# A change to a kernel

A Trainium2 kernel in raw Bass. Each change is traced through the code before it is run; then its result is given, and at the end why.

## The inputs

The reference program's inputs, by name, type and shape:

~~~text
x: float32 [1250, 128]
src: int32 [20000]
dst: int32 [20000]
edge_attr_50: float32 [20000, 50]
edge_weight: float32 [20000]
L0_gnn_f_w0: float32 [50, 128]
L0_gnn_f_b0: float32 [128]
L0_gnn_f_w1: float32 [128, 128]
L0_gnn_f_b1: float32 [128]
L0_gnn_f_w2: float32 [128, 128]
L0_gnn_f_b2: float32 [128]
L0_gnn_f_w3: float32 [128, 128]
L0_gnn_f_b3: float32 [128]
L0_gnn_lin1_w: float32 [128, 128]
L0_gnn_lin2_w: float32 [128, 128]
L0_gnn_lin2_b: float32 [128]
L0_gnn_lin_w: float32 [128, 128]
L0_gnn_lin_b: float32 [128]
~~~

## The kernel

This version passes the check below. Parts that the changes do not touch are left out, as marked.

~~~python
from contextlib import ExitStack
import concourse.bass as bass
from concourse import mybir
NODES, EDGES, FEAT, EDGE_FEAT = 1250, 20000, 128, 50
CUTOFF = 10.0
PI = 3.141592653589793
LN_EPS = 1e-5
TILE = 125
TILES = EDGES // TILE
TILES_PER_GROUP = 4
GROUP = TILE * TILES_PER_GROUP
GROUPS = EDGES // GROUP
PAIRS = GROUPS // 2
PAIR_TILES = 2 * TILES_PER_GROUP
ROWS = 128
NODE_CHUNKS = -(-NODES // ROWS)
NODES_PAD = NODE_CHUNKS * ROWS
FULL_CHUNKS = NODES // ROWS
REST = NODES - FULL_CHUNKS * ROWS
WINDOW = 64
MAX_PASSES = -(-NODES // WINDOW)
LAST_WINDOW = 2 * WINDOW
AGG_COLS = NODES + LAST_WINDOW
ODD_BASE = 64
RAW_GROUPS = 2
LN_STEPS = 8
GATHER_SLOTS = 8
TURN_PAIRS = 4
TURNS = PAIRS // TURN_PAIRS
LAST_TURN = TURNS - 1
LOAD_TURNS = PAIRS // 2
PICK_TILE = TILES_PER_GROUP - 1
FIRST_PICK = 3
PICKS = PAIRS - 1 - FIRST_PICK
def gathers_of(g):
    return TILES_PER_GROUP - (g % 2 and FIRST_PICK <= g // 2 < PAIRS - 1)
def uses_through(k):
    return k // TURN_PAIRS + (k % TURN_PAIRS > 0)
def gnn_layer(nc, lin1_xT, x_nodes, srcT, edge_tables, picked_src, dst_groups, edge_attrT, w_mlp, w_node, biases, row_b3, out):
    fp32 = mybir.dt.float32
    int32 = mybir.dt.int32
    bf16 = mybir.dt.bfloat16
    fp16 = mybir.dt.float16
    ALU = mybir.AluOpType
    ACT = mybir.ActivationFunctionType
    AX_X = mybir.AxisListType.X
    GELU = ACT.Gelu_apprx_tanh
    with ExitStack() as ctx:
        def sb(name, shape, dt=fp32):
            return ctx.enter_context(nc.sbuf_tensor(name, shape, dt))
        def sem(name):
            return ctx.enter_context(nc.semaphore(name))
        lin1_xT_sb = sb("lin1_xT_sb", [FEAT, FEAT + NODES_PAD])
        w_mlp_sb = sb("w_mlp_sb", [FEAT, 4, FEAT])
        w_node_sb = sb("w_node_sb", [FEAT, 2, FEAT])
        biases_sb = sb("biases_sb", [FEAT, 5])
        row_b3_sb = sb("row_b3_sb", [TILE, FEAT])
        xT_biased = sb("xT_biased", [FEAT, NODES_PAD])
        x_redo = sb("x_redo", [FEAT, LAST_WINDOW])
        xf_sb = sb("xf_sb", [ROWS, NODE_CHUNKS, FEAT])
        xf_dram = nc.dram_tensor("xf_dram", [NODES, FEAT], fp32, kind="Internal").ap()
        tables = sb("tables", [ROWS, 2, TILES], int32)
        dst_f = sb("dst_f", [TILE, TILES])
        dst_rel = sb("dst_rel", [TILE, TILES])
        clamped = sb("clamped", [TILE, TILES])
        cosine = sb("cosine", [TILE, TILES])
        inside = sb("inside", [TILE, TILES])
        not_above = sb("not_above", [TILE, TILES])
        half_cos = sb("half_cos", [TILE, TILES])
        cut = sb("cut", [TILE, TILES])
        half_pi = sb("half_pi", [TILE, 1])
        act_scratch = sb("act_scratch", [TILE, 2])
        dstg_i = sb("dstg_i", [GROUPS, GROUP], int32)
        dstg_f = sb("dstg_f", [GROUPS, GROUP])
        lo_hi = sb("lo_hi", [GROUPS, 2])
        ident = sb("ident", [ROWS, ROWS])
        ones = sb("ones", [GROUPS, ROWS])
        diag = sb("diag", [GROUPS, 2, GROUPS])
        iota_i = sb("iota_i", [ROWS, MAX_PASSES * WINDOW], int32)
        iota_f = sb("iota_f", [ROWS, MAX_PASSES * WINDOW])
        lo_row = sb("lo_row", [1, GROUPS])
        last_lo = sb("last_lo", [ROWS, 1])
        last_hi = sb("last_hi", [1, 1])
        last_span = sb("last_span", [1, 1])
        spans = sb("spans", [1, GROUPS])
        max_span = sb("max_span", [1, 1])
        pass_needed = sb("pass_needed", [1, MAX_PASSES])
# ... lines 88 to 104 left out
        messages = sb("messages", [TILE, 4, TILES_PER_GROUP, FEAT])
        hit = sb("hit", [TILE, PAIR_TILES, WINDOW])
        onehot = sb("onehot", [TILE, 2, PAIR_TILES, WINDOW])
        hit_last = sb("hit_last", [TILE, PAIR_TILES, LAST_WINDOW])
        onehot_last = sb("onehot_last", [TILE, PAIR_TILES, LAST_WINDOW])
        aggT = sb("aggT", [FEAT, AGG_COLS])
        picked_i = sb("picked_i", [1, PICKS * TILE], int32)
# ... lines 112 to 117 left out
        nodeT = sb("nodeT", [FEAT, NODES_PAD])
        redoT = sb("redoT", [FEAT, LAST_WINDOW])
        stats = sb("stats", [ROWS, NODE_CHUNKS + 1, 6])
        mean_var = sb("mean_var", [ROWS, NODE_CHUNKS + 1, 2])
# ... lines 122 to 125 left out
        normed = sb("normed", [ROWS, NODE_CHUNKS, FEAT])
        normed_redo = sb("normed_redo", [LAST_WINDOW, FEAT])
        def bank(name):
            return ctx.enter_context(nc.psum_tensor(name, [128, 512], fp32))
# ... lines 130 to 139 left out
        out_bank = (ps23[1], ps_pick, ps1[0][:, 2 * FEAT:4 * FEAT])
        redo_bank = ps1[1][:, 0:LAST_WINDOW]
        out_redo = ps23[0][0:LAST_WINDOW, 0:FEAT]
        columns_bank = ps_agg[0:TILE, LAST_WINDOW:LAST_WINDOW + WINDOW]
        cut_from = LAST_WINDOW + WINDOW
        cut_bank = ps_agg[0:TILE, cut_from:cut_from + TILES]
        last_columns = ps_agg[0:TILE, cut_from + TILES:cut_from + TILES + LAST_WINDOW]
        def out_rows_of(c):
            k = c // 4
            return out_bank[k][:, (c - 4 * k) * FEAT:(c - 4 * k + 1) * FEAT]
# ... lines 150 to 170 left out
        edge_loaded = [sem(f"edge_loaded_{s}") for s in range(2)]
        loads_drained = sem("loads_drained")
        raw_landed = [sem(f"raw_landed_{g}") for g in range(RAW_GROUPS)]
        raw_turned = sem("raw_turned")
# ... lines 175 to 178 left out
        xf_stored = sem("xf_stored")
        out_stored = sem("out_stored")
        consts_ready = sem("consts_ready")
        diag_ready = sem("diag_ready")
# ... lines 183 to 201 left out
        scatter_done = sem("scatter_done")
        agg_added = sem("agg_added")
        last_landed = [sem(f"last_landed_{t}") for t in range(TILES_PER_GROUP)]
        last_message = sem("last_message")
        columns_copied = sem("columns_copied")
        copies_begun = sem("copies_begun")
        raw_used = sem("raw_used")
        gather_landed = [sem(f"gather_landed_{s}") for s in range(GATHER_SLOTS)]
        x_biased = sem("x_biased")
        pass_closed = sem("pass_closed")
        redo_normed = sem("redo_normed")
        stats_seen = sem("stats_seen")
        node2_done = sem("node2_done")
        node_gelu_done = sem("node_gelu_done")
        node3_done = sem("node3_done")
        ln_step = sem("ln_step")
        var_done = sem("var_done")
        std_done = sem("std_done")
        shift_done = sem("shift_done")
        normed_done = [sem(f"normed_done_{k}") for k in range(3)]
        message_credit = GATHER_SLOTS
        agg_credit = 2
        bias4_credit = 2
        close_credit = 3
        block = ctx.enter_context(nc.Block())
        @block.sync
        def _(sp):
            def load_edges(pair, slot):
                for b in range(2):
                    sp.dma_start(edge_in[b * ODD_BASE:b * ODD_BASE + EDGE_FEAT, slot, :],
                                 edge_attrT[bass.ds(pair, 1), b, :, :].rearrange("o f e -> (o f) e"))\
                        .then_inc(edge_loaded[slot], 16)
            sp.dma_start(src_idx[:, :], srcT).then_inc(src_loaded, 16)
            sp.dma_start(lin1_xT_sb[:, 0:x_split], lin1_xT[:, 0:x_split]).then_inc(x_first_loaded, 16)
            sp.dma_start(lin1_xT_sb[:, x_split:FEAT + NODES], lin1_xT[:, x_split:FEAT + NODES])\
                .then_inc(x_second_loaded, 16)
            sp.dma_start(tables[:, :, :], edge_tables).then_inc(tables_loaded, 16)
            load_edges(0, 0)
            load_edges(1, 1)
            xf_rows = xf_dram[0:FULL_CHUNKS * ROWS, :].rearrange("(c p) f -> p c f", p=ROWS)
            for k, (c0, c1) in enumerate(chunk_cuts):
                sp.wait_ge(xf_copied, k + 1)
                full = min(c1, FULL_CHUNKS)
                sp.dma_start(xf_rows[:, c0:full, :], xf_sb[:, c0:full, :]).then_inc(xf_stored, 16)
            sp.dma_start(xf_dram[FULL_CHUNKS * ROWS:NODES, :], xf_sb[0:REST, FULL_CHUNKS, :]).then_inc(xf_stored, 16)
            sp.wait_ge(passes_ready, 1)
            passes = sp.value_load(passes_i[0:1, 0:1], min_val=1, max_val=MAX_PASSES)
            sp.wait_ge(last_base_ready, 1)
            out_rows = out[0:FULL_CHUNKS * ROWS, :].rearrange("(c p) f -> p c f", p=ROWS)
            with sp.Fori(0, passes) as r:
                redo_row = sp.value_load(redo_col[0:1, bass.ds(r, 1)], min_val=0, max_val=NODES - LAST_WINDOW)
                with sp.Fori(0, LOAD_TURNS) as j:
                    next_even = sp.snap((j * 2 + 2) % PAIRS)
                    next_odd = sp.snap((j * 2 + 3) % PAIRS)
                    sp.wait_ge(l1_done, r * GROUPS + j * 4 + 2)
                    load_edges(next_even, 0)
                    sp.wait_ge(l1_done, r * GROUPS + j * 4 + 4)
                    load_edges(next_odd, 1)
                for k, (c0, c1) in enumerate(pieces):
                    sp.wait_ge(normed_done[k], r + 1)
                    full = min(c1, FULL_CHUNKS)
                    sp.dma_start(out_rows[:, c0:full, :], normed[:, c0:full, :]).then_inc(out_stored, 16)
                sp.dma_start(out[FULL_CHUNKS * ROWS:NODES, :], normed[0:REST, FULL_CHUNKS, :]).then_inc(out_stored, 16)
                sp.wait_ge(redo_normed, r + 1)
                sp.wait_ge(out_stored, r * 80 + 64)
                sp.sem_inc(pass_closed, 1)
                sp.dma_start(out[bass.ds(redo_row, LAST_WINDOW), :], normed_redo[:, :]).then_inc(out_stored, 16)
            for q in range(2):
                sp.wait_ge(edge_loaded[q], passes * (32 * LOAD_TURNS) + 32)
                sp.sem_inc(loads_drained, 1)
            sp.wait_ge(out_stored, passes * 80)
            sp.sem_inc(loads_drained, 1)
        @block.gpsimd
        def _(pool):
            nc.gpsimd.iota(iota_i[:, :], pattern=[[1, MAX_PASSES * WINDOW]], base=0, channel_multiplier=0)\
                .then_inc(consts_ready, 1)
            nc.gpsimd.memset(ones[:, :], 1.0).then_inc(consts_ready, 1)
            nc.gpsimd.memset(ident[:, :], 0.0).then_inc(consts_ready, 1)
            nc.gpsimd.iota(node_ids_i[:, :], pattern=[[ROWS, NODE_CHUNKS]], base=0, channel_multiplier=1)\
                .then_inc(consts_ready, 1)
            pool.wait_ge(consts_ready, 4)
            nc.gpsimd.affine_select(out=ident[:, :], in_=ident[:, :], compare_op=ALU.not_equal, fill=1.0,
                                    base=0, pattern=[[-1, ROWS]], channel_multiplier=1).then_inc(consts_ready, 1)
            pool.wait_ge(src_loaded, 16)
            for g in range(RAW_GROUPS):
                for t in range(TILES_PER_GROUP):
                    tile = g * TILES_PER_GROUP + t
                    nc.gpsimd.indirect_dma_start(
                        out=raw_x[:, g, t, :], out_offset=None, in_=x_nodes[:, :],
                        in_offset=bass.IndirectOffsetOnAxis(ap=src_idx[:, tile:tile + 1], axis=0),
                    ).then_inc(raw_landed[g], 16)
            pool.wait_ge(passes_ready, 1)
            passes = pool.value_load(passes_i[0:1, 0:1], min_val=1, max_val=MAX_PASSES)
            pool.wait_ge(xf_stored, 64)
            with pool.Fori(0, passes) as r:
                for g in range(RAW_GROUPS, GROUPS):
                    b = g % GATHER_SLOTS
                    ahead = g - (GATHER_SLOTS - 1) - (GATHER_SLOTS if g // 2 == TURN_PAIRS else 0)
                    pool.wait_ge(message_done, r * GROUPS + (message_credit + ahead))
                    pool.sem_inc(group_begun, 1)
                    for t in range(gathers_of(g)):
                        tile = g * TILES_PER_GROUP + t
                        nc.gpsimd.indirect_dma_start(
                            out=gathered[0:TILE, b, t, :], out_offset=None, in_=xf_dram[:, :],
                            in_offset=bass.IndirectOffsetOnAxis(ap=src_idx[0:TILE, tile:tile + 1], axis=0),
                        ).then_inc(gather_landed[b] if g < GROUPS - 1 else last_landed[t], 16)
        @block.scalar
        def _(act):
            act.dma_start(dstg_i[:, :], dst_groups).then_inc(groups_loaded, 16)
            act.dma_start(w_mlp_sb[:, :, :], w_mlp).then_inc(w_loaded, 16)
            act.dma_start(biases_sb[:, :], biases).then_inc(w_loaded, 16)
            act.dma_start(row_b3_sb[:, :], row_b3.to_broadcast((TILE, FEAT))).then_inc(w_loaded, 16)
            act.dma_start(picked_i[:, :], picked_src).then_inc(picked_loaded, 16)
            act.wait_ge(clamped_ready, 2)
            nc.scalar.activation(cosine[:, :], clamped[:, :], ACT.Sin, bias=half_pi[:, 0:1],
                                 scale=-PI / CUTOFF).then_inc(cosine_ready, 1)
            for k, (c0, c1) in enumerate(chunk_cuts):
                act.wait_ge(xf_product, k + 1)
                nc.scalar.activation(xf_sb[:, c0:c1, :], xf_bank[k][:, 0:(c1 - c0) * FEAT]
                                     .rearrange("p (c f) -> p c f", f=FEAT), ACT.Copy).then_inc(xf_copied, 1)
            nc.scalar.activation(act_scratch[:, 0:1], half_pi[:, 0:1], GELU)
            act.dma_start(w_node_sb[:, :, :], w_node).then_inc(late_loaded, 16)
            def gelu(out_ap, in_ap, layer, done):
                if layer is None:
                    nc.scalar.activation(out_ap, in_ap, GELU).then_inc(done, 1)
                else:
                    nc.scalar.activation(out_ap, in_ap, GELU, bias=biases_sb[:, layer:layer + 1]).then_inc(done, 1)
            act.wait_ge(w_loaded, 48)
            def gelu1(before, p, b):
                act.wait_ge(l1_done, before * (2 * TURN_PAIRS) + (2 * p + b + 1))
                gelu(h1[:, b, :], ps1[b][:, 0:GROUP], 0, act1_done)
            def gelu2(before, p, b):
                act.wait_ge(l2_done, before * (2 * TURN_PAIRS) + (2 * p + b + 1))
                gelu(h2[:, b, :], ps23[b][:, 0:GROUP], 1, act2_done)
            def gelu3(before, p, b):
                act.wait_ge(l3_done, before * (2 * TURN_PAIRS) + (2 * p + b + 1))
                gelu(h3[:, b, :], ps23[b][:, 0:GROUP], 2, act3_done)
            def gelu4(before, p, b):
                act.wait_ge(bias4_done, before * (2 * TURN_PAIRS) + (2 * p + b + bias4_credit + 1))
                slot = (2 * p + b) % 4
                gelu(h4[:, slot, :, :], pre4[:, slot, :, :], None, act4_done)
            def copy_raw(r, g):
                act.wait_ge(raw_turned, r * RAW_GROUPS + g + 1)
                nc.scalar.activation(raw_xT[:, g, :], ps_raw[g][:, :], ACT.Copy).then_inc(raw_copied, 1)
# ... lines 346 to 348 left out
            act.wait_ge(passes_ready, 1)
            passes = act.value_load(passes_i[0:1, 0:1], min_val=1, max_val=MAX_PASSES)
            with act.Fori(0, passes) as r:
                first = r * TURNS
                gelu2(first, 0, 0)
# ... lines 354 to 358 left out
                def pair(before, p):
                    gelu4(before, p - 1, 0)
                    gelu2(before, p, 0)
                    gelu2(before, p, 1)
                    gelu4(before, p - 1, 1)
                    gelu1(before, p + 1, 0)
                    gelu1(before, p + 1, 1)
                    if p == 1:
                        copy_raw(r, 0)
                        copy_raw(r, 1)
                    elif p == 3:
                        nc.scalar.activation(xT_biased[:, :], xT_sb, ACT.Identity, bias=biases_sb[:, 4:5])\
                            .then_inc(x_biased, 1)
                        act.wait_ge(last_base_ready, 1)
                        redo = act.value_load(redo_col[0:1, bass.ds(r, 1)], min_val=0, max_val=NODES - LAST_WINDOW)
                        nc.scalar.activation(x_redo[:, :], lin1_xT_sb[:, bass.ds(redo + FEAT, LAST_WINDOW)], ACT.Identity,
                                             bias=biases_sb[:, 4:5]).then_inc(x_biased, 1)
                    gelu3(before, p, 0)
                    gelu3(before, p, 1)
# ... lines 378 to 385 left out
                def node_gelu(k):
                    n0, n1 = pieces[k][0] * ROWS, pieces[k][1] * ROWS
                    act.wait_ge(node2_done, r * 4 + (k + 1))
                    gelu(nodeT[:, n0:n1], node_bank[k][:, 0:n1 - n0], 3, node_gelu_done)
                def root(k, c0, c1):
                    act.wait_ge(var_done, r * 4 + (k + 1))
                    nc.scalar.activation(std[:, c0:c1].rearrange("p (c o) -> p c o", o=1), mean_var[:, c0:c1, 1:2],
                                         ACT.Sqrt, bias=eps[:, 0:1]).then_inc(std_done, 1)
                node_gelu(0)
# ... lines 395 to 405 left out
                act.wait_ge(node2_done, r * 4 + 4)
                gelu(redoT[:, :], redo_bank, 3, node_gelu_done)
                nc.scalar.activation(act_scratch[:, 1:2], half_pi[:, 0:1], ACT.Sqrt)
                root(3, NODE_CHUNKS, NODE_CHUNKS + 1)
                act.sem_inc(pass_closed, 1)
        @block.tensor
        def _(pe):
            pe.wait_ge(pad_zeroed, 1)
            for k, (c0, c1) in enumerate(chunk_cuts):
                if k == 0:
                    pe.wait_ge(x_first_loaded, 16)
                if k == 1:
                    pe.wait_ge(x_second_loaded, 16)
                for c in range(c0, c1):
                    last = nc.tensor.matmul(xf_bank[k][:, (c - c0) * FEAT:(c - c0 + 1) * FEAT],
                                            xT_sb[:, c * ROWS:(c + 1) * ROWS], lin1_sb, start=True, stop=True)
                last.then_inc(xf_product, 1)
            pe.wait_ge(consts_ready, 5)
            pe.wait_ge(diag_ready, 2)
            nc.tensor.matmul(ps_agg[:, 0:2 * GROUPS], ones[0:GROUPS, :],
                             diag[:, :, :].rearrange("p a g -> p (a g)"), start=True, stop=True).then_inc(rows_ready, 1)
            pe.wait_ge(w_loaded, 48)
            def layer1(loads, slot):
                pe.wait_ge(edge_loaded[slot], loads)
                for b in range(2):
                    rows = slice(b * ODD_BASE, b * ODD_BASE + EDGE_FEAT)
                    nc.tensor.matmul(ps1[b][:, 0:GROUP], w0[b], edge_in[rows, slot, :],
                                     start=True, stop=True).then_inc(l1_done, 1)
            layer1(32, 0)
            pe.wait_ge(passes_ready, 1)
            passes = pe.value_load(passes_i[0:1, 0:1], min_val=1, max_val=MAX_PASSES)
            with pe.Fori(0, passes) as r:
                def layer2(before, p, b):
                    pe.wait_ge(act1_done, before * (2 * TURN_PAIRS) + (2 * p + b + 1))
                    nc.tensor.matmul(ps23[b][:, 0:GROUP], w_mlp_sb[:, 1, :], h1[:, b, :],
                                     start=True, stop=True).then_inc(l2_done, 1)
                def layer3(before, p, b):
                    pe.wait_ge(act2_done, before * (2 * TURN_PAIRS) + (2 * p + b + 1))
                    nc.tensor.matmul(ps23[b][:, 0:GROUP], w_mlp_sb[:, 2, :], h2[:, b, :],
                                     start=True, stop=True).then_inc(l3_done, 1)
                def layer4(before, p, b):
                    g = before * (2 * TURN_PAIRS) + (2 * p + b)
                    pe.wait_ge(act3_done, g + 1)
                    pe.wait_ge(bias4_done, g + (bias4_credit - 1))
                    for t in range(TILES_PER_GROUP):
                        last = nc.tensor.matmul(ps4[b][0:TILE, t * FEAT:(t + 1) * FEAT],
                                                h3[:, b, t * TILE:(t + 1) * TILE], w_mlp_sb[:, 3, :],
                                                start=True, stop=True)
                    last.then_inc(l4_done, 1)
                def next_layer1(before, p):
                    layer1(before * (16 * TURN_PAIRS) + 32 * ((p + 1) // 2 + 1), (p + 1) % 2)
                def scatter_last(t):
                    b, tile = t // TILES_PER_GROUP, t % TILES_PER_GROUP
                    if t == 0:
                        pe.wait_ge(message_done, r * GROUPS + (GROUPS - 1 + message_credit))
                    elif b == 1 and tile < TILES_PER_GROUP - 1:
                        pe.wait_ge(last_message, r * (TILES_PER_GROUP - 1) + tile + 1)
                    elif b == 1:
                        pe.wait_ge(message_done, r * GROUPS + (GROUPS + message_credit))
                    ins = nc.tensor.matmul(ps_agg[:, 0:LAST_WINDOW], messages[:, 2 + b, tile, :], onehot_last[:, t, :],
                                           start=(t == 0), stop=(t == PAIR_TILES - 1))
                    if t == PAIR_TILES - 1:
                        ins.then_inc(scatter_done, 2)
                def scatter(before, p, b):
                    g, slot = before * (2 * TURN_PAIRS) + (2 * p + b), (2 * p + b) % 4
                    pe.wait_ge(message_done, g + (message_credit + 1))
                    pe.wait_ge(agg_added, before * (2 * TURN_PAIRS) + (2 * p + agg_credit))
                    for t in range(TILES_PER_GROUP):
                        last = nc.tensor.matmul(ps_agg[:, b * WINDOW:(b + 1) * WINDOW], messages[:, slot, t, :],
                                                onehot[:, p % 2, b * TILES_PER_GROUP + t, :],
                                                start=(t == 0), stop=(t == TILES_PER_GROUP - 1))
                    last.then_inc(scatter_done, 1)
                def turn_raw(g):
                    pe.wait_ge(raw_landed[g], 16 * TILES_PER_GROUP)
                    pe.wait_ge(agg_added, r * GROUPS + agg_credit)
                    pe.wait_ge(message_done, r * GROUPS + message_credit)
                    for t in range(TILES_PER_GROUP):
                        last = nc.tensor.matmul(ps_raw[g][:, t * ROWS:(t + 1) * ROWS], raw_x[:, g, t, :], ident[:, :],
                                                start=True, stop=True)
                    last.then_inc(raw_turned, 1)
                def lin1_raw(g):
                    pe.wait_ge(raw_copied, r * RAW_GROUPS + g + 1)
                    for t in range(TILES_PER_GROUP):
                        last = nc.tensor.matmul(ps_raw[g][:, t * FEAT:(t + 1) * FEAT],
                                                raw_xT[:, g, t * ROWS:(t + 1) * ROWS], lin1_sb, start=True, stop=True)
                    last.then_inc(raw_product, 1)
                def spread_pick_row(before, turn, p):
                    pe.wait_ge(picked_cast, r + 1)
                    pe.wait_ge(message_done, before * (2 * TURN_PAIRS) + (2 * p + message_credit))
                    nc.tensor.matmul(ps_pick[:, 3 * FEAT:3 * FEAT + TILE], ones_row[:, :],
                                     picked_f[0:1, bass.ds(turn * (TURN_PAIRS * TILE) + (p - FIRST_PICK) * TILE, TILE)],
                                     start=True, stop=True).then_inc(pick_row_done, 1)
                def pick_rows(turn, p):
                    pe.wait_ge(pick_ready, r * PICKS + turn * TURN_PAIRS + (p - FIRST_PICK + 1))
                    for c in range(NODE_CHUNKS):
                        last = nc.tensor.matmul(ps_pick[0:TILE, 0:3 * FEAT], pick[:, c, :],
                                                xf_parts[:, c, :, :].rearrange("p a f -> p (a f)"),
                                                start=(c == 0), stop=(c == NODE_CHUNKS - 1))
                    last.then_inc(pick_done, 1)
                def add_residual(k):
                    c0, c1 = pieces[k]
                    for c in range(c0, c1):
                        nc.tensor.matmul(out_rows_of(c), xT_biased[:, c * ROWS:(c + 1) * ROWS], ident[:, :],
                                         start=(c == c0), stop=False)
                def pair(before, turn, p, prologue):
                    if p == 1:
                        pe.wait_ge(parts_ready, 1)
                    layer4(before, p - 1, 0)
                    layer2(before, p, 0)
                    layer4(before, p - 1, 1)
                    layer2(before, p, 1)
                    next_layer1(before, p)
                    if p == 1:
                        turn_raw(0)
                        turn_raw(1)
                    elif p == 2:
                        lin1_raw(0)
                        lin1_raw(1)
                    elif p - 2 >= FIRST_PICK or not prologue:
                        pick_rows(turn, p - 2)
                    layer3(before, p, 0)
                    if p >= 2:
                        scatter(before, p - 2, 0)
                    layer3(before, p, 1)
                    if p - 1 >= FIRST_PICK or not prologue:
                        spread_pick_row(before, turn, p - 1)
                    if p >= 2:
                        scatter(before, p - 2, 1)
                pe.wait_ge(pass_closed, r * 3 + close_credit)
                first = r * TURNS
                layer2(first, 0, 0)
                layer2(first, 0, 1)
                next_layer1(first, 0)
                layer3(first, 0, 0)
                layer3(first, 0, 1)
                for p in range(1, 2 * TURN_PAIRS):
                    pair(first, 0, p, True)
                with pe.Fori(1, LAST_TURN) as j:
                    for p in (4, 5, 6, 7):
                        pair(r * TURNS + j, j, p, False)
                last = r * TURNS + LAST_TURN
                pick_rows(LAST_TURN, 2)
                layer4(last, 3, 0)
                pe.wait_ge(late_loaded, 16)
                pe.wait_ge(x_biased, r * 2 + 2)
                pe.wait_ge(last_base_ready, 1)
                redo = pe.value_load(redo_col[0:1, bass.ds(r, 1)], min_val=0, max_val=NODES - LAST_WINDOW)
                pe.wait_ge(act3_done, r * GROUPS + GROUPS)
                add_residual(0)
                scatter(last, 2, 0)
                layer4(last, 3, 1)
                scatter(last, 2, 1)
                add_residual(1)
                pe.wait_ge(agg_added, r * GROUPS + (GROUPS - 2 + agg_credit))
                pe.wait_ge(act1_done, r * GROUPS + (GROUPS + 2))
                def lin2(k):
                    n0, n1 = pieces[k][0] * ROWS, pieces[k][1] * ROWS
                    nc.tensor.matmul(node_bank[k][:, 0:n1 - n0], w_node_sb[:, 0, :], aggT[:, n0:n1],
                                     start=True, stop=True).then_inc(node2_done, 1)
                def lin(k):
                    c0, c1 = pieces[k]
                    pe.wait_ge(node_gelu_done, r * 4 + (k + 1))
                    if k == 2:
                        add_residual(2)
                    for c in range(c0, c1):
                        last = nc.tensor.matmul(out_rows_of(c), nodeT[:, c * ROWS:(c + 1) * ROWS], w_node_sb[:, 1, :],
                                                start=False, stop=(c == c1 - 1))
                    last.then_inc(node3_done, 1)
                lin2(0)
                lin2(1)
                lin2(2)
                lin(0)
                lin(1)
                lin(2)
                for t in range(TILES_PER_GROUP):
                    scatter_last(t)
                nc.tensor.matmul(out_redo, x_redo[:, :], ident[:, :], start=True, stop=False)
                for t in range(TILES_PER_GROUP, PAIR_TILES):
                    scatter_last(t)
                pe.wait_ge(agg_added, r * GROUPS + (GROUPS + agg_credit))
                nc.tensor.matmul(redo_bank, w_node_sb[:, 0, :], aggT[:, bass.ds(redo, LAST_WINDOW)],
                                 start=True, stop=True).then_inc(node2_done, 1)
                pe.wait_ge(node_gelu_done, r * 4 + 4)
                nc.tensor.matmul(out_redo, redoT[:, :], w_node_sb[:, 1, :], start=False, stop=True).then_inc(node3_done, 1)
        @block.vector
        def _(dve):
            steps = [0]
            def chain(ins):
                steps[0] += 1
                ins.then_inc(setup_step, 1)
                dve.wait_ge(setup_step, steps[0])
            nc.vector.memset(xT_sb[:, NODES:NODES_PAD], 0.0).then_inc(pad_zeroed, 1)
            nc.vector.memset(half_pi[:, :], PI / 2).then_inc(clamped_ready, 1)
            nc.vector.memset(eps[:, :], LN_EPS).then_inc(pass_closed, close_credit)
            nc.vector.memset(h4[:, 0, 0, :], 0.0).then_inc(message_done, message_credit)
            nc.vector.memset(h4[:, 1, 0, :], 0.0).then_inc(bias4_done, bias4_credit)
            chain(nc.vector.memset(aggT[:, :], 0.0))
            dve.wait_ge(groups_loaded, 16)
            chain(nc.vector.tensor_copy(dstg_f[:, :], dstg_i[:, :]))
            nc.vector.tensor_reduce(lo_hi[:, 0:1], dstg_f[:, :], axis=AX_X, op=ALU.min)
            chain(nc.vector.tensor_reduce(lo_hi[:, 1:2], dstg_f[:, :], axis=AX_X, op=ALU.max))
            dve.wait_ge(consts_ready, 5)
            nc.vector.tensor_scalar(diag[:, 0, :], ident[0:GROUPS, 0:GROUPS], lo_hi[:, 0:1], None, ALU.mult).then_inc(diag_ready, 1)
            nc.vector.tensor_scalar(diag[:, 1, :], ident[0:GROUPS, 0:GROUPS], lo_hi[:, 1:2], None, ALU.mult).then_inc(diag_ready, 1)
            dist = tables[0:TILE, 1, :].bitcast(fp32)
            dve.wait_ge(tables_loaded, 16)
            nc.vector.tensor_scalar(clamped[:, :], dist, 0.0, CUTOFF, ALU.max, ALU.min).then_inc(clamped_ready, 1)
            nc.vector.tensor_copy(iota_f[:, :], iota_i[:, :])
            nc.vector.tensor_copy(dst_f[:, :], tables[0:TILE, 0, :])
            nc.vector.tensor_scalar(not_above[:, :], dist, CUTOFF, None, ALU.is_le)
            chain(nc.vector.tensor_scalar(inside[:, :], dist, 0.0, 0.5, ALU.is_ge, ALU.mult))
            nc.vector.tensor_copy(node_ids[:, :], node_ids_i[:, :])
            dve.wait_ge(rows_ready, 1)
            starts = iota_f[0:1, :].rearrange("p (w n) -> p w n", n=WINDOW)[:, :, 0:1]
            nc.vector.tensor_copy(lo_row[:, :], ps_agg[0:1, 0:GROUPS])
            nc.vector.tensor_reduce(last_lo[:, :], ps_agg[:, GROUPS - 2:GROUPS], axis=AX_X, op=ALU.min)
            chain(nc.vector.tensor_reduce(last_hi[:, :], ps_agg[0:1, 2 * GROUPS - 2:2 * GROUPS], axis=AX_X, op=ALU.max))
            nc.vector.tensor_tensor(spans[:, 0:GROUPS - 2], ps_agg[0:1, GROUPS:2 * GROUPS - 2], lo_row[:, 0:GROUPS - 2],
                                    ALU.subtract)
            chain(nc.vector.tensor_tensor(last_span[:, :], last_hi[:, :], last_lo[0:1, :], ALU.subtract))
            chain(nc.vector.tensor_scalar(spans[:, GROUPS - 2:GROUPS], last_span[:, :].to_broadcast((1, 2)),
                                          float(WINDOW) / LAST_WINDOW, None, ALU.mult))
            chain(nc.vector.tensor_reduce(max_span[:, :], spans[:, :], axis=AX_X, op=ALU.max))
            chain(nc.vector.tensor_scalar(pass_needed[:, :], starts.rearrange("p w o -> p (w o)"), max_span[:, 0:1],
                                          None, ALU.is_le))
            chain(nc.vector.tensor_reduce(passes_f[:, :], pass_needed[:, :], axis=AX_X, op=ALU.add))
            nc.vector.tensor_copy(passes_i[:, :], passes_f[:, :]).then_inc(passes_ready, 1)
            dve.wait_ge(xf_copied, 3)
            xf_whole = [xf_bank[k][:, 0:(c1 - c0) * FEAT].rearrange("p (c f) -> p c f", f=FEAT)
                        for k, (c0, c1) in enumerate(chunk_cuts)]
            parts = [[xf_parts[:, c0:c1, part, :] for c0, c1 in chunk_cuts] for part in range(3)]
            for k in range(3):
                last = nc.vector.tensor_copy(parts[0][k], xf_whole[k])
            chain(last)
            for k in range(3):
                last = nc.vector.tensor_tensor(xf_whole[k], xf_whole[k], parts[0][k], ALU.subtract)
            chain(last)
            for k in range(3):
                last = nc.vector.tensor_copy(parts[1][k], xf_whole[k])
            chain(last)
            for k in range(3):
                last = nc.vector.tensor_tensor(parts[2][k], xf_whole[k], parts[1][k], ALU.subtract)
            last.then_inc(parts_ready, 1)
            chain(nc.vector.tensor_tensor(
                base_raw[:, :, :], starts.to_broadcast((1, MAX_PASSES, GROUPS)),
                ps_agg[0:1, 0:GROUPS].rearrange("p (o g) -> p o g", o=1).to_broadcast((1, MAX_PASSES, GROUPS)),
                ALU.add))
            nc.vector.tensor_scalar(base_col[:, :], base_raw[:, :, :].rearrange("p w g -> p (w g)"), float(NODES),
                                    None, ALU.min)
            chain(nc.vector.tensor_scalar(last_base_raw[:, :], starts.rearrange("p w o -> p (w o)"),
                                          float(LAST_WINDOW) / WINDOW, last_lo[0:1, 0:1], ALU.mult, ALU.add))
            nc.vector.tensor_scalar(last_col[:, :], last_base_raw[:, :], float(NODES), None, ALU.min)
            nc.vector.tensor_scalar(redo_col[:, :], last_base_raw[:, :], float(NODES - LAST_WINDOW), None, ALU.min)\
                .then_inc(last_base_ready, 1)
            first_last = TILES - PAIR_TILES
# ... lines 661 to 671 left out
            dve.wait_ge(passes_ready, 1)
            passes = dve.value_load(passes_i[0:1, 0:1], min_val=1, max_val=MAX_PASSES)
            dve.wait_ge(w_loaded, 48)
            with dve.Fori(0, passes) as r:
                nodes = iota_f[0:TILE, bass.ds(r * WINDOW, WINDOW)]
                columns = columns_bank.rearrange("p (o n) -> p o n", o=1).to_broadcast((TILE, PAIR_TILES, WINDOW))
                def add_bias4(before, p, b):
                    dve.wait_ge(l4_done, before * (2 * TURN_PAIRS) + (2 * p + b + 1))
                    nc.vector.tensor_tensor(
                        pre4[:, (2 * p + b) % 4, :, :], ps4[b][0:TILE, :].rearrange("p (t f) -> p t f", f=FEAT),
                        row_b3_sb[:, :].rearrange("p (o f) -> p o f", o=1).to_broadcast((TILE, TILES_PER_GROUP, FEAT)),
                        ALU.add).then_inc(bias4_done, 1)
                def weigh_onehot(turn, p):
                    tiles = bass.ds(turn * (TURN_PAIRS * PAIR_TILES) + p * PAIR_TILES, PAIR_TILES)
                    dst = dst_rel[:, tiles].rearrange("p (t o) -> p t o", o=1).to_broadcast((TILE, PAIR_TILES, WINDOW))
                    factor = cut_bank[:, tiles].rearrange("p (t o) -> p t o", o=1).to_broadcast((TILE, PAIR_TILES, WINDOW))
                    nc.vector.tensor_tensor(hit[:, :, :], dst, columns, ALU.is_equal).then_inc(hit_done, 1)
                    dve.wait_ge(hit_done, r * (PAIRS - 1) + turn * TURN_PAIRS + (p + 1))
                    return nc.vector.tensor_tensor(onehot[:, p % 2, :, :], hit[:, :, :], factor, ALU.mult)
                def message(before, p, b, rows_of_x):
                    dve.wait_ge(act4_done, before * (2 * TURN_PAIRS) + (2 * p + b + 1))
                    slot = (2 * p + b) % 4
                    return nc.vector.tensor_tensor(messages[:, slot, :, :], h4[:, slot, :, :], rows_of_x, ALU.mult)
                def message_raw(g):
                    dve.wait_ge(raw_product, r * RAW_GROUPS + g + 1)
                    return message(first, 0, g, ps_raw[g][0:TILE, :].rearrange("p (t f) -> p t f", f=FEAT))
                def columns_to_psum():
                    dve.wait_ge(raw_used, r + 1)
                    dve.sem_inc(copies_begun, 1)
                    nc.vector.tensor_copy(columns_bank, nodes).then_inc(columns_copied, 1)
                    nc.vector.tensor_copy(cut_bank, cut[:, :]).then_inc(columns_copied, 1)
                    pass_start = iota_f[0:TILE, bass.ds(r * WINDOW, 1)]
                    nc.vector.tensor_scalar(last_columns, iota_f[0:TILE, 0:LAST_WINDOW], pass_start, pass_start,
                                            ALU.add, ALU.add).then_inc(columns_copied, 1)
                    dve.wait_ge(columns_copied, r * 3 + 3)
                last_tiles = slice(TILES - PAIR_TILES, TILES)
                last_shape = (TILE, PAIR_TILES, LAST_WINDOW)
                def hit_last_pair():
                    nc.vector.tensor_tensor(
                        hit_last[:, :, :], dst_rel[:, last_tiles].rearrange("p (t o) -> p t o", o=1).to_broadcast(last_shape),
                        last_columns.rearrange("p (o n) -> p o n", o=1).to_broadcast(last_shape), ALU.is_equal)\
                        .then_inc(hit_last_done, 1)
                def weigh_last_pair():
                    dve.wait_ge(hit_last_done, r + 1)
                    nc.vector.tensor_tensor(
                        onehot_last[:, :, :], hit_last[:, :, :],
                        cut_bank[:, last_tiles].rearrange("p (t o) -> p t o", o=1).to_broadcast(last_shape), ALU.mult)
                def landed(slot, turn, p, per_use, per_pass, extra):
                    dve.wait_ge(gather_landed[slot],
                                r * (per_use * per_pass + extra) + turn * per_use + (per_use * uses_through(p) + extra))
                def message_even(before, turn, p):
                    slot = 2 * p % GATHER_SLOTS
                    landed(slot, turn, p, 64, TURNS - (p % TURN_PAIRS == 0), 0)
                    message(before, p, 0, gathered[0:TILE, slot, :, :]).then_inc(message_done, 1)
                def sum_pick(turn, p, slot):
                    number = r * PICKS + turn * TURN_PAIRS + (p - FIRST_PICK + 1)
                    dve.wait_ge(pick_done, number)
                    nc.vector.tensor_reduce(
                        gathered[0:TILE, slot, PICK_TILE, :].rearrange("p (f o) -> p f o", o=1),
                        ps_pick[0:TILE, 0:3 * FEAT].rearrange("p (a f) -> p f a", f=FEAT),
                        axis=AX_X, op=ALU.add).then_inc(pick_summed, 1)
                    dve.wait_ge(pick_summed, number)
                def message_odd(before, turn, p, picked):
                    slot = (2 * p + 1) % GATHER_SLOTS
                    if picked:
                        sum_pick(turn, p, slot)
                    landed(slot, turn, p, 48, TURNS - (p % TURN_PAIRS in (0, TURN_PAIRS - 1)),
                           16 if 0 < p % TURN_PAIRS < FIRST_PICK else 0)
                    message(before, p, 1, gathered[0:TILE, slot, :, :]).then_inc(message_done, 1)
                def message_last(before, t):
                    if t == 0:
                        dve.wait_ge(act4_done, before * (2 * TURN_PAIRS) + 2 * TURN_PAIRS)
                    dve.wait_ge(last_landed[t], r * 16 + 16)
                    ins = nc.vector.tensor_tensor(messages[:, 3, t, :], h4[:, 3, t, :],
                                                  gathered[0:TILE, GATHER_SLOTS - 1, t, :], ALU.mult)
                    if t < TILES_PER_GROUP - 1:
                        ins.then_inc(last_message, 1)
                    else:
                        ins.then_inc(message_done, 1)
                def build_pick(turn, p):
                    dve.wait_ge(pick_row_done, r * PICKS + turn * TURN_PAIRS + (p - FIRST_PICK + 1))
                    row = ps_pick[:, 3 * FEAT:3 * FEAT + TILE].rearrange("p (o e) -> p o e", o=1)\
                        .to_broadcast((ROWS, NODE_CHUNKS, TILE))
                    ids = node_ids[:, :].rearrange("p (c o) -> p c o", o=1).to_broadcast((ROWS, NODE_CHUNKS, TILE))
                    nc.vector.tensor_tensor(pick[:, :, :], row, ids, ALU.is_equal).then_inc(pick_ready, 1)
                def add_windows(before, p):
                    cols = [dve.value_load(base_col[0:1, bass.ds(before * (2 * TURN_PAIRS) + (2 * p + b), 1)], min_val=0, max_val=NODES)
                            for b in range(2)]
                    for b in range(2):
                        dve.wait_ge(scatter_done, before * (2 * TURN_PAIRS) + (2 * p + 2))
                        dve.wait_ge(agg_added, before * (2 * TURN_PAIRS) + (agg_credit + 2 * p + b))
                        window = aggT[:, bass.ds(cols[b], WINDOW)]
                        nc.vector.tensor_tensor(window, window, ps_agg[:, b * WINDOW:(b + 1) * WINDOW], ALU.add).then_inc(agg_added, 1)
                def pair(before, turn, p, prologue):
                    add_bias4(before, p - 1, 0)
                    add_bias4(before, p - 1, 1)
                    if p == 2:
                        message_raw(0).then_inc(raw_used, 1)
                        columns_to_psum()
                        weigh_onehot(turn, 0).then_inc(message_done, 1)
                        message_raw(1).then_inc(message_done, 1)
                    else:
                        weigh_onehot(turn, p - 2)
                        if prologue and p == 4:
                            hit_last_pair()
                        elif prologue and p == 5:
                            weigh_last_pair()
                        message_even(before, turn, p - 2)
                        message_odd(before, turn, p - 2, p - 2 >= FIRST_PICK or not prologue)
                    if p - 1 >= FIRST_PICK or not prologue:
                        build_pick(turn, p - 1)
                    add_windows(before, p - 2)
# ... lines 784 to 789 left out
                for p in range(2, 2 * TURN_PAIRS):
                    pair(first, 0, p, True)
                with dve.Fori(1, LAST_TURN) as j:
                    for p in (4, 5, 6, 7):
                        pair(r * TURNS + j, j, p, False)
                last = r * TURNS + LAST_TURN
                weigh_onehot(LAST_TURN, 2)
                message_even(last, LAST_TURN, 2)
                add_bias4(last, 3, 0)
                message_odd(last, LAST_TURN, 2, True)
                add_bias4(last, 3, 1)
                add_windows(last, 2)
                col = dve.value_load(last_col[0:1, bass.ds(r, 1)], min_val=0, max_val=NODES)
                ln = [0]
                def ln_chain(ins):
                    ln[0] += 1
                    ins.then_inc(ln_step, 1)
                    dve.wait_ge(ln_step, r * LN_STEPS + ln[0])
                def variance(k, c0, c1):
                    dve.wait_ge(node3_done, r * 4 + (k + 1))
                    for c in range(c0, c1):
                        ins = nc.vector.bn_stats(stats[:, c, :], out_redo if c == NODE_CHUNKS else out_rows_of(c))
                    ln_chain(ins)
                    dve.sem_inc(stats_seen, 1)
                    for c in range(c0, c1):
                        ins = nc.vector.bn_aggr(mean_var[:, c, :], stats[:, c, :])
                    ins.then_inc(var_done, 1)
                def invert(k, c0, c1):
                    dve.wait_ge(std_done, r * 4 + (k + 1))
                    ln_chain(nc.vector.reciprocal(rstd[:, c0:c1], std[:, c0:c1]))
                def negate_mean(c0, c1):
                    nc.vector.scalar_tensor_tensor(
                        shift[:, c0:c1].rearrange("p (c o) -> p c o", o=1), mean_var[:, c0:c1, 0:1], -1.0,
                        rstd[:, c0:c1].rearrange("p (c o) -> p c o", o=1), ALU.mult, ALU.mult).then_inc(shift_done, 1)
                def normalise(c):
                    return nc.vector.tensor_scalar(normed[:, c, :], out_rows_of(c),
                                                   mean_var[:, c, 0:1], rstd[:, c:c + 1], ALU.subtract, ALU.mult)
# ... lines 827 to 841 left out
                dve.wait_ge(agg_added, r * GROUPS + (GROUPS - 2 + agg_credit))
                window = aggT[:, bass.ds(col, LAST_WINDOW)]
                nc.vector.tensor_tensor(window, window, ps_agg[:, 0:LAST_WINDOW], ALU.add).then_inc(agg_added, 2)
                normalise(6)
                normalise(7).then_inc(normed_done[1], 1)
# ... lines 847 to 849 left out
                invert(3, NODE_CHUNKS, NODE_CHUNKS + 1)
                nc.vector.tensor_scalar(normed_redo[:, :], out_redo, mean_var[:, NODE_CHUNKS, 0:1],
                                        rstd[:, NODE_CHUNKS:NODE_CHUNKS + 1], ALU.subtract, ALU.mult)\
                    .then_inc(redo_normed, 1)
                dve.sem_inc(pass_closed, 1)
                assert ln[0] == LN_STEPS
_INS = ["lin1_xT", "x_nodes", "srcT", "edge_tables", "picked_src", "dst_groups", "edge_attrT", "w_mlp", "w_node", "biases",
        "row_b3"]
def kernel(**inputs):
# ... lines 859 to 863 left out
    def per_edge(a):
        return np.pad(a.reshape(TILES, TILE).T, ((0, ROWS - TILE), (0, 0)))
# ... lines 866 to 879 left out
    }
    nc = bacc.Bacc("TRN2", target_bir_lowering=False, num_devices=1)
    arrays, args = {}, []
    for name in _INS:
        a = np.ascontiguousarray(data[name])
        arrays[f"in_{name}"] = a
        args.append(nc.dram_tensor(f"in_{name}", a.shape, mybir.dt.from_np(a.dtype), kind="ExternalInput").ap())
    args.append(nc.dram_tensor("out_0", (NODES, FEAT), mybir.dt.float32, kind="ExternalOutput").ap())
# ... lines 888 to 891 left out
~~~

## The check

Each version is built for the chip and then run in the instruction-level simulator with its race detector on. The run must end, and the outputs must be finite and agree with the reference within bounds. A version can fail by a data race, a semaphore race, a deadlock, NaN or inf, wrong values, a read of memory that it has not written, or a refusal by the build. The simulator fills memory that was never written with NaN and refuses most reads of bytes that still belong to an earlier tile. The race detector takes semaphore waits and drains, with what follows from them, as order. Queue order serves between TensorE's matmuls and transposes, except in the row-tile case below; on another engine it does not order a compute instruction's write after an earlier compute instruction's read, whatever the distance. It also counts as data races, when nothing orders them, two engines on one PSUM bank and 32-partition quadrant, reads included; two matmuls from different row tiles of one tiling mode into one bank and quadrant; and two Pool instructions in which different Q7 cores both read or both write the same 16 partitions, the cores being counted from each operand's start partition. A wait on an engine's compute instruction covers its earlier compute instructions. Most reads of SBUF or PSUM bytes last written under another tensor's name are refused, padding included.

## Change 1, to the kernel above

~~~diff
--- before.py
+++ after.py
@@ -17,9 +17,9 @@
 NODES_PAD = NODE_CHUNKS * ROWS
 FULL_CHUNKS = NODES // ROWS
 REST = NODES - FULL_CHUNKS * ROWS
-WINDOW = 64
+WINDOW = 32
 MAX_PASSES = -(-NODES // WINDOW)
-LAST_WINDOW = 2 * WINDOW
+LAST_WINDOW = 4 * WINDOW
 AGG_COLS = NODES + LAST_WINDOW
 ODD_BASE = 64
 RAW_GROUPS = 2
@@ -506,7 +506,7 @@
                     c0, c1 = pieces[k]
                     for c in range(c0, c1):
                         nc.tensor.matmul(out_rows_of(c), xT_biased[:, c * ROWS:(c + 1) * ROWS], ident[:, :],
-                                         start=(c == c0), stop=False)
+                                         start=(c == c0), stop=(c == c1 - 1))
                 def pair(before, turn, p, prologue):
                     if p == 1:
                         pe.wait_ge(parts_ready, 1)
@@ -569,7 +569,7 @@
                         add_residual(2)
                     for c in range(c0, c1):
                         last = nc.tensor.matmul(out_rows_of(c), nodeT[:, c * ROWS:(c + 1) * ROWS], w_node_sb[:, 1, :],
-                                                start=False, stop=(c == c1 - 1))
+                                                start=True, stop=True)
                     last.then_inc(node3_done, 1)
                 lin2(0)
                 lin2(1)
@@ -579,14 +579,14 @@
                 lin(2)
                 for t in range(TILES_PER_GROUP):
                     scatter_last(t)
-                nc.tensor.matmul(out_redo, x_redo[:, :], ident[:, :], start=True, stop=False)
+                nc.tensor.matmul(out_redo, x_redo[:, :], ident[:, :], start=True, stop=True)
                 for t in range(TILES_PER_GROUP, PAIR_TILES):
                     scatter_last(t)
                 pe.wait_ge(agg_added, r * GROUPS + (GROUPS + agg_credit))
                 nc.tensor.matmul(redo_bank, w_node_sb[:, 0, :], aggT[:, bass.ds(redo, LAST_WINDOW)],
                                  start=True, stop=True).then_inc(node2_done, 1)
                 pe.wait_ge(node_gelu_done, r * 4 + 4)
-                nc.tensor.matmul(out_redo, redoT[:, :], w_node_sb[:, 1, :], start=False, stop=True).then_inc(node3_done, 1)
+                nc.tensor.matmul(out_redo, redoT[:, :], w_node_sb[:, 1, :], start=True, stop=True).then_inc(node3_done, 1)
         @block.vector
         def _(dve):
             steps = [0]
~~~

### Trace

1. Hunks, in order.
   - `WINDOW` goes from 64 to 32 and `LAST_WINDOW = 4 * WINDOW` stays 128. `MAX_PASSES` goes from 20 to 40. This touches iota tables, `hit`, `onehot`, the `ps_agg` column layout, base columns and spans.
   - `add_residual`: `stop` becomes true on the last chunk; banks of `out_bank`.
   - `lin`: `start=False` becomes `start=True, stop=True`; same banks.
   - `out_redo` residual: `stop=True`.
   - `out_redo` final product: `start=True`; `ps23[0]`.

2. Sizes with `WINDOW` 32. MAX_PASSES = ceil(1250/32) = 40, and 40*32 = 1280 = 20*64, so `iota_i` and `iota_f` keep 1280 columns. `base_raw` is indexed (1, MAX_PASSES, GROUPS), GROUPS = 40, so it grows from 800 to 1600 fp32, 3200 bytes more, and `base_col` likewise. `hit` is PAIR_TILES*WINDOW*4 = 8*32*4 = 1024 bytes against 2048; `onehot` goes from 4096 to 2048. Growth is about 6.4 KB plus small arrays, less 3 KB saved. The total cannot be formed from the printed lines.

3. `ps_agg` layout. `columns_bank` is 128:160, `cut_from` = 160, `cut_bank` 160:320, `last_columns` 320:448. All fit in 512. The scatter windows are 0:32 and 32:64. The rows product occupies 0:80 before the passes. No overlap arises.

4. Does the pass count still cover each group? `pass_needed` compares `starts` (0, 32, 64, ...) with `max_span`. A span of s needs floor(s/32)+1 passes, which the sum gives. For the last pair, the scale is `float(WINDOW) / LAST_WINDOW` = 0.25, so a last span of L yields 0.25L against 32p, meaning 128p <= L. That is consistent. Exactness: multiplication by 0.25 is exact.

5. Which places assume the old ratio of 2? `last_columns` is `iota + pass_start + pass_start`, with `pass_start = iota_f[.., r * WINDOW]` = 32r. It gives 64r + 0..127. `last_base_raw` uses `float(LAST_WINDOW) / WINDOW` = 4, so 128r + last_lo. In pass 0 both are zero. In pass 1 the hit columns begin at 64 while the accumulation base is at 128: a mismatch. It matters only if passes > 1 and some last-pair destinations reach those columns; columns 64..127 would be counted again, and placed 64 too far.

6. Does the input need a second pass? Sorted destinations give 500 edges per group over 1250 nodes at 16 edges per node on average, about 31 nodes wide. The span is hi - lo; the largest of 40 groups is very probably 32 or more, and a span of 32 makes `starts` = 32 satisfy `is_le`, so two passes. With 64 one pass sufficed. The data generator is not printed, so the exact span is not established. If two passes run, the pair's span is about 62, so columns 64.. receive hits only when a relative destination is at least 64; those would be wrong.

7. Do the later hunks matter regardless? Trace bank 0 in pass 0. `add_residual(0)` writes `xT_biased.T @ ident` for chunks c0..c1-1, with `start` only on c0: the remaining chunks find clear bits and overwrite. It leaves x plus bias in the bank, bits set on the columns.
   Formerly `lin(0)` issued `start=False`, so `nodeT` times `w_node_sb[:, 1, :]` was added on. Now every chunk has `start=True`. The Trainium skill's PSUM page states that a `first_mm` matmul clears the bits of the zone and then overwrites its output elements. Hence `out_rows_of(c)` holds only the MLP product; the residual x + bias is lost.

8. Does the repeated `start=True` within one bank damage neighbouring chunks? It clears bits, not data; each chunk is written once, with no later accumulation. Banks stay finite. In bank k = 2, `add_residual(2)` runs just before and is likewise overwritten.

9. Is the residual added elsewhere? `variance` runs `bn_stats` on `out_rows_of(c)` directly, and `normalise` subtracts the mean from the same rows. Lines 827 to 841 and 847 to 849 are left out, but the printed `normalise(6)` and `normalise(7)` read the bank alone into `normed`. `x_biased` feeds nothing else printed. So rows of chunks 6 and 7 are LayerNorm of the MLP product without x and b, far from the reference.

10. `out_redo`: `x_redo` is written to `ps23[0]`, then `redoT` with `start=True` overwrites. `normed_redo` also lacks the residual, and those rows reach `out`. Queue order covers the two TensorE writes, and `node3_done` is still incremented on the last one.

11. Can a race or a hang precede this? Semaphore increments and waits are unchanged by the PSUM flags. With two passes, waits scale by r: `pass_closed` r*3+3, `out_stored` r*80+64, `raw_turned` r*2+g+1. The same multi-pass forms serve any count. `value_load` bounds use MAX_PASSES = 40, and `base_col` is clamped to NODES, so `aggT[:, 1250:1282]` stays inside 1378 columns. `turn_raw` re-waits on `raw_landed` at 64, already met. `raw_x` is printed as read only. No printed line gives a cycle or an unwritten read.

12. Forecast: the certain fault on every schedule is the lost residual, in every output row whose normalisation is printed; the pass-1 column mismatch is possible besides. The run should end with finite but wrong outputs. A multi-pass race or a build refusal remains a lesser risk.

Verdict before the run: it gives wrong values (chance of passing: 2 in 100).

### Result

The version failed with a data race.

~~~text
RaceCondition: Single-core race (core 0)
WRITE(out_0) without proper synchronization with prior op WRITE(out_0) that updates out_stored to 80, but this WRITE only waited on out_stored >= 64. Both are SDMA packets (numbered per (queue, engine) ring, over the whole run, in the order their producers registered them): prior is packets on HWDGE queue of SP (qSPDynamicHW) engines 0,1,2,3,4,5,6,7,8,9,10,11,12,13,14,15 (#56 on engine 0); current is packets on HWDGE queue of SP (qSPDynamicHW) engines 0,1,2,3,4,5,6,7,8,9,10,11,12,13 (#100 on engine 0): the two DMAs spray these bytes over their engines differently (or the simulator does not kno [cut]
Prior Instruction I-165 :  SP DMACopy out=[dt.float32@out_0_set:R[SP_tmp_163][[128, 128], [1, 128]], R64[SP_bcreg1_lo:SP_bcreg1_hi]] in=[dt.float32@normed_redo_set:[[128, 128], [1, 128]], R64[SP_bcreg1_lo:SP_bcreg1_hi]] queue=qSPDynamicHW mode=Copy oob_is_err=True cce_op=AluOpType.bypass single_packet=False ant_dge_precooked=True  update:S[out_stored]+=16
Current Instruction I-153 :  SP DMACopy out=[dt.float32@out_0_set+147456:[[128, 98], [1, 128]]] in=[dt.float32@normed_set+1152:[[1280, 98], [1, 128]]] queue=qSPDynamicHW mode=Copy oob_is_err=True cce_op=AluOpType.bypass single_packet=False ant_dge_precooked=True  update:S[out_stored]+=16
~~~

## Trying a fix

The prior write is the redo DMA from `normed_redo`, which brings `out_stored` to 80 at the end of pass 0. The current one is the 98-row store of the next pass, issued on only `out_stored >= 64` (`r * 80 + 64`, r = 0). The message is cut after the spraying. `WINDOW = 32` most likely sets it off by needing a second pass. The redo DMA also still reads `normed_redo` when the next pass may write it. A repair can wait for `r * 80 + 80` before `pass_closed`; that orders the stores and, through the tensor queue's wait, the vector write. A wait only before the stores would leave that read open. Two further faults stand: step 5's pass offset, 64r against a base of 128r, and steps 7 and 10's lost residual. The products must add, inside groups that the residuals open.

~~~diff
--- before.py
+++ after.py
@@ -265,6 +265,7 @@
                 sp.wait_ge(redo_normed, r + 1)
                 sp.wait_ge(out_stored, r * 80 + 64)
+                sp.dma_start(out[bass.ds(redo_row, LAST_WINDOW), :], normed_redo[:, :]).then_inc(out_stored, 16)
+                sp.wait_ge(out_stored, r * 80 + 80)
                 sp.sem_inc(pass_closed, 1)
-                sp.dma_start(out[bass.ds(redo_row, LAST_WINDOW), :], normed_redo[:, :]).then_inc(out_stored, 16)
             for q in range(2):
                 sp.wait_ge(edge_loaded[q], passes * (32 * LOAD_TURNS) + 32)
@@ -507,5 +508,5 @@
                     for c in range(c0, c1):
                         nc.tensor.matmul(out_rows_of(c), xT_biased[:, c * ROWS:(c + 1) * ROWS], ident[:, :],
-                                         start=(c == c0), stop=(c == c1 - 1))
+                                         start=(c == c0), stop=False)
                 def pair(before, turn, p, prologue):
                     if p == 1:
@@ -570,5 +571,5 @@
                     for c in range(c0, c1):
                         last = nc.tensor.matmul(out_rows_of(c), nodeT[:, c * ROWS:(c + 1) * ROWS], w_node_sb[:, 1, :],
-                                                start=True, stop=True)
+                                                start=False, stop=(c == c1 - 1))
                     last.then_inc(node3_done, 1)
                 lin2(0)
@@ -580,5 +581,5 @@
                 for t in range(TILES_PER_GROUP):
                     scatter_last(t)
-                nc.tensor.matmul(out_redo, x_redo[:, :], ident[:, :], start=True, stop=True)
+                nc.tensor.matmul(out_redo, x_redo[:, :], ident[:, :], start=True, stop=False)
                 for t in range(TILES_PER_GROUP, PAIR_TILES):
                     scatter_last(t)
@@ -587,5 +588,5 @@
                                  start=True, stop=True).then_inc(node2_done, 1)
                 pe.wait_ge(node_gelu_done, r * 4 + 4)
-                nc.tensor.matmul(out_redo, redoT[:, :], w_node_sb[:, 1, :], start=True, stop=True).then_inc(node3_done, 1)
+                nc.tensor.matmul(out_redo, redoT[:, :], w_node_sb[:, 1, :], start=False, stop=True).then_inc(node3_done, 1)
         @block.vector
         def _(dve):
@@ -702,6 +703,7 @@
                     nc.vector.tensor_copy(cut_bank, cut[:, :]).then_inc(columns_copied, 1)
                     pass_start = iota_f[0:TILE, bass.ds(r * WINDOW, 1)]
-                    nc.vector.tensor_scalar(last_columns, iota_f[0:TILE, 0:LAST_WINDOW], pass_start, pass_start,
-                                            ALU.add, ALU.add).then_inc(columns_copied, 1)
+                    nc.vector.scalar_tensor_tensor(
+                        last_columns, pass_start.to_broadcast((TILE, LAST_WINDOW)), float(LAST_WINDOW) / WINDOW,
+                        iota_f[0:TILE, 0:LAST_WINDOW], ALU.mult, ALU.add).then_inc(columns_copied, 1)
                     dve.wait_ge(columns_copied, r * 3 + 3)
                 last_tiles = slice(TILES - PAIR_TILES, TILES)
~~~

Each pass now ends with all five stores landed, so the next pass can overwrite neither `out` nor `normed_redo` early. The wait needs only DMAs already issued, so it adds no cycle. The last columns become 128r + 0..127, matching their base, and the residual sums return. No space is added. The risks are the build's view of the broadcast with a register offset, and another race of the second pass in lines left out. Both seem smaller than the chance of passing. Chance of passing: 73 in 100.

The patched version passed the check.

The run confirms that the patched version, with `WINDOW = 32` kept, meets the race and value checks; it was not run on a chip. SP's wait for `r * 80 + 80` cures the reported fault, and the later `pass_closed` also orders the next write of `normed_redo`; the redo store no longer overlaps the next pass's stores to `out`. All the flag edits of the change are taken back. No hunk was tested alone, so the new last-column offset is not proven. `sp.wait_ge(out_stored, passes * 80)` now only repeats a wait.

## Why change 1 failed

The rule, from the DMA page of the Trainium skill: one queue does not order a later DMA's write after an earlier DMA's write, and a wait for the earlier DMA's full completion count does. In the failing version the redo store's count is next covered only by the wait for `r * 80 + 64` at r = 1, which is 144 and stands after that pass's first four stores.

The same SP lines stand in the passing kernel. What protected them there is likely a single pass at `WINDOW = 64`.

On a chip the late pass-0 rows could overwrite pass-1 rows. The whole pass between makes that improbable in time (not run).

The trace in hindsight. Step 11 went wrong. It listed "`out_stored` r*80+64" and closed with "The same multi-pass forms serve any count", without tracing r = 1, although step 6 had called two passes very probable. The printed SP loop shows a fifth store issued after the wait for 64, and four more stores to `out` before the next wait on `out_stored`. `redo_row` is at most 1122, so its 128 rows can overlap those stores. Step 11 also called `raw_x` read only; Pool's `indirect_dma_start` writes it before the loop. Step 12 carried the error on: it forecast that the run should end and ranked a multi-pass race as a lesser risk.

Steps 7 to 10 describe a real value fault, but the race was met first, so those wrong values were not seen. The patched version has `start=False` on the products again and met the value check. Step 5's mismatch is real for r = 1, with columns from 64 against a base of 128, both counted from `last_lo`. Its "placed 64 too far" leaves out that `last_col` is clamped to `NODES`: it holds only for `last_lo` up to 1122, and above that the sums land in columns from 1250 on, which by the printed lines feed no stored row. The patched version makes both 128r, but whether the input has a hit at a relative destination of 64 or more in the last pair is not established.

To carry over. When a constant change can raise a loop from one trip to two, trace the second trip's stores against the last store of the first, and where they can write the same bytes, look for a wait for that store's full semaphore count between them.
